# A change to a kernel

A Trainium2 kernel in raw Bass for eight cores. Each change is traced through the code before it is run; then its result is given, and at the end why.

## The reference

~~~python
import numpy as np
import jax
import jax.numpy as jnp
def _softmax(x, axis=-1):
    return jax.nn.softmax(x, axis=axis)
def _gelu(x):
    return jax.nn.gelu(x, approximate=True)
def _silu(x):
    return jax.nn.silu(x)
def _sigmoid(x):
    return jax.nn.sigmoid(x)
def _layernorm(x, axis=-1, eps=1e-05):
    m = jnp.mean(x, axis=axis, keepdims=True)
    v = jnp.var(x, axis=axis, keepdims=True)
    return (x - m) / jnp.sqrt(v + eps)
def _scatter_add(tgt, idx, src, axis=0):
    return tgt.at[idx].add(src)
def _segment_sum(src, seg, n):
    return jax.ops.segment_sum(src, seg, n)
kernel_name = 'mk_cond_resid_d1_seqx_r4_a0b8fd'
def setup_inputs(seed: int=0):
    np.random.seed(seed)
    _w = jnp.asarray
    def _rec_inputs():
        import jax
        import jax.numpy as jnp
        _rk = jax.random.key(seed)
        x = -0.000125 + 0.9999 * jax.random.normal(jax.random.fold_in(_rk, 1), (32, 256, 256), jnp.float32)
        _lenS = 256 - jax.random.randint(jax.random.fold_in(_rk, 7), (32,), 0, max(1, 256 // 4) + 1, jnp.int32)
        _lenS2 = 256 - jax.random.randint(jax.random.fold_in(_rk, 8), (32,), 0, max(1, 256 // 4) + 1, jnp.int32)
        cond_1024 = -0.00493535 + 1.00056 * jax.random.normal(jax.random.fold_in(_rk, 11), (32, 256), jnp.float32)
        return (x, cond_1024)
    x, cond_1024 = _rec_inputs()
    def _L0_cond_setup():
        import jax, jax.numpy as jnp
        import numpy as np
        import math
        N, T, D, H = (64, 128, 256, 256)
        key = jax.random.key(seed)
        k1, k2, k3, k4 = jax.random.split(key, 4)
        x = jax.random.normal(k1, (N, T, D), dtype=jnp.float32)
        h0 = jax.random.normal(k2, (N, H), dtype=jnp.float32)
        Wx = jax.random.normal(k3, (D, 4 * H), dtype=jnp.float32) / math.sqrt(D)
        Wh = jax.random.normal(k4, (H, 4 * H), dtype=jnp.float32) / math.sqrt(H)
        b = jnp.zeros((4 * H,), dtype=jnp.float32)
        return {'x': x, 'h0': h0, 'Wx': Wx, 'Wh': Wh, 'b': b}
    _L0_cond_all = _L0_cond_setup()
    _L0_cond_in = {k: v for k, v in _L0_cond_all.items() if k in ('Wx', 'Wh', 'b')}
    del _L0_cond_all
    return {'x': x, 'cond_1024': cond_1024, 'L0_cond_Wx': _L0_cond_in['Wx'], 'L0_cond_Wh': _L0_cond_in['Wh'], 'L0_cond_b': _L0_cond_in['b']}
def reference(x, cond_1024, L0_cond_Wx, L0_cond_Wh, L0_cond_b):
    import jax
    import jax.numpy as jnp
    def _L0_cond_ref(x, h0, Wx, Wh, b):
        import jax, jax.numpy as jnp
        import numpy as np
        import math
        N, T, D, H = (64, 128, 256, 256)
        Hdim = h0.shape[1]
        xW = jnp.einsum('ntd,dg->ntg', x, Wx) + b
        def step(carry, xw_t):
            prev_h, prev_c = carry
            a = xw_t + prev_h @ Wh
            i = jax.nn.sigmoid(a[:, :Hdim])
            f = jax.nn.sigmoid(a[:, Hdim:2 * Hdim])
            o = jax.nn.sigmoid(a[:, 2 * Hdim:3 * Hdim])
            g = jnp.tanh(a[:, 3 * Hdim:])
            next_c = f * prev_c + i * g
            next_h = o * jnp.tanh(next_c)
            return ((next_h, next_c), next_h)
        c0 = jnp.zeros_like(h0)
        _, hs = jax.lax.scan(step, (h0, c0), jnp.swapaxes(xW, 0, 1))
        return jnp.swapaxes(hs, 0, 1)
    x = x + _L0_cond_ref(x, cond_1024, L0_cond_Wx, L0_cond_Wh, L0_cond_b)
    return x
_drawn_inputs = setup_inputs
def setup_inputs(seed=0):
    import zlib
    import numpy as np
    out = dict(_drawn_inputs(seed))
    spreads = {'L0_cond_b': (0.0, 0.1)}
    factors = {'cond_1024': 4.679}
    for name, (base, spread) in spreads.items():
        noise = np.random.default_rng([zlib.crc32(name.encode()), seed]).standard_normal(out[name].shape)
        drawn = base * np.exp(spread * noise) if base else spread * noise
        out[name] = jnp.asarray(drawn.astype(out[name].dtype))
    for name, factor in factors.items():
        out[name] = (out[name] * factor).astype(out[name].dtype)
    return out
~~~

## The kernel

This version passes the check below.

~~~python
from contextlib import ExitStack
import concourse.bass as bass
from concourse import mybir
F32 = mybir.dt.float32
F16 = mybir.dt.float16
BF16 = mybir.dt.bfloat16
F32R = mybir.dt.float32r
I32 = mybir.dt.int32
ACT = mybir.ActivationFunctionType
ALU = mybir.AluOpType
AX_X = mybir.AxisListType.X
CORES = 8
P = 128
B, T, D, H = 32, 256, 256, 256
GATES = 4
ROWS = B // CORES
SEGMENTS = 16
SEG_LEN = T // SEGMENTS
COLS = SEGMENTS * ROWS
BLOCKS = H // P
REGIONS = GATES * BLOCKS
GATE_I, GATE_F, GATE_O, GATE_G = range(GATES)
ORDER = tuple((gate, m) for m in range(BLOCKS) for gate in (GATE_I, GATE_F, GATE_G)) + ((GATE_O, 0), (GATE_O, 1))
R_IFG = (range(0, 3), range(3, 6))
R_O = range(6, 8)
PARTS = 3
HALF = SEG_LEN // 2
BANKS = 8
GATE_BANKS = 3
TILE_BANKS = BANKS - GATE_BANKS
BANK = 512
WARM_UP = 11
H_SCALE = 2.0 ** 14
W_TOP = 2.0 ** 14
W_LEAST = 2.0 ** -20
EXPONENT = 0x7F800000
TOLERANCE = 2.0 ** -19
PLAN = [(HALF, SEG_LEN), (0, 3 * SEG_LEN // 4), (0, 0), (0, 0)]
GENERAL = [(0, 0)] * SEGMENTS
class Step:
    def __init__(self, t, sweep, place, coarse, opens, last):
        self.t, self.sweep, self.place = t, sweep, place
        self.coarse = coarse
        self.opens = opens
        self.fine = not coarse
        self.last = last
def steps_of(plan, t0, sweep0):
    flat = [(n, place) for n, (first, _) in enumerate(plan) for place in range(first, SEG_LEN)]
    steps = [Step(t0 + at, sweep0 + n, place, place < plan[n][1], place == plan[n][0] and sweep0 + n > 0, n == len(plan) - 1)
             for at, (n, place) in enumerate(flat)]
    for step, after in zip(steps, steps[1:]):
        step.fine = step.fine or not after.coarse
    return steps
MAIN = steps_of(PLAN, 0, 0)
REST = steps_of(GENERAL, len(MAIN), len(PLAN))
FIRST_FINE = next(s.t for s in MAIN if s.fine)
FULL_FROM = {next(s.t for s in MAIN if not s.coarse): REGIONS,
             next(s.t for s in MAIN if not s.coarse and s.place < HALF): 2 * REGIONS}
LAST_SWEEP = len(PLAN) - 1
W_PIECES = 2 * BLOCKS
CUT_BY_DVE = 2
COARSE, FULL = ([(half, r, full) for half in (1, 0) for r in range(REGIONS)] for full in (False, True))
TILES = COARSE + FULL
NUMBER = [(FULL if full else COARSE).index((half, r, full)) + 1 for half, r, full in TILES]
PRODUCTS = [(tile, kind, k) for tile in range(REGIONS, len(TILES)) for kind in (("hi", "lo", "cross") if TILES[tile][2] else ("hi",))
            for k in range(BLOCKS)]
STEP_PRODUCTS = [0,0]+[4]*4+[7]*9+[6]*5+[3]
assert sum(STEP_PRODUCTS) == len(PRODUCTS)
def products_of(t):
    before = sum(STEP_PRODUCTS[:t])
    return PRODUCTS[before:before + STEP_PRODUCTS[t]] if t < len(STEP_PRODUCTS) else []
def tiles_done(t, full):
    return [tile for tile, kind, k in (products_of(t - 1) if t > 0 else [])
            if TILES[tile][2] == full and k == BLOCKS - 1 and kind == ("cross" if full else "hi")]
WHOLE, FEW, REST_OF_HALF = slice(0, HALF), slice(0, HALF // 2), slice(HALF // 2, HALF)
COPIES = {"act": [(0, WHOLE), (1, WHOLE), (4, FEW), (2, WHOLE), (5, FEW), (7, FEW), (6, REST_OF_HALF), (5, REST_OF_HALF), (3, REST_OF_HALF)],
          "dve": [(3, FEW), (6, FEW), (7, REST_OF_HALF), (4, REST_OF_HALF)]}
FIRST_PRODUCTS = [(0, tile) for tile in range(5)] + [(1, 0), (1, 1), (1, 2), (0, 5), (1, 3), (0, 6), (1, 4), (0, 7), (1, 5), (1, 6), (1, 7)]
LATER_COARSE = [tile for tile in range(REGIONS, len(TILES)) if not TILES[tile][2]]
for tile in LATER_COARSE:
    COPIES["act" if NUMBER[tile] % 2 else "dve"].append((tile, WHOLE))
COARSE_FROM = {1: (range(REGIONS), FEW), HALF // 2: (range(REGIONS), REST_OF_HALF), HALF: (LATER_COARSE, WHOLE)}
STORE_ENDS = (4, 8, 12, 14, 15, 16)
def lstm_residual(nc, x, h0, Wx, Wh, bias, eye, out):
    ctx = ExitStack()
    with ctx:
        def sb(name, shape, dt=F32):
            return ctx.enter_context(nc.sbuf_tensor(name, shape, dt))
        def sem(name):
            return ctx.enter_context(nc.semaphore(name))
        wx_raw = sb("wx_raw", [P, BLOCKS, REGIONS, P])
        wx_hi = sb("wx_hi", [P, BLOCKS, REGIONS, P], F32R)
        wx_lo = sb("wx_lo", [P, BLOCKS, REGIONS, P], F32R)
        wh_raw = sb("wh_raw", [P, BLOCKS, REGIONS, P])
        wh_hi = sb("wh_hi", [P, BLOCKS, REGIONS, P], F16)
        wh_lo = sb("wh_lo", [P, BLOCKS, REGIONS, P], F16)
        bias_sb = sb("bias_sb", [P, REGIONS])
        eye_sb = sb("eye_sb", [P, P])
        eye_scaled = sb("eye_scaled", [P, P], F32R)
        eye_coarse = sb("eye_coarse", [P, P], BF16)
        w_max_of = sb("w_max_of", [P, W_PIECES + 1])
        w_max = sb("w_max", [P, 1])
        w_all_max = sb("w_all_max", [P, 1])
        w_pow2 = sb("w_pow2", [P, 1])
        w_inv = sb("w_inv", [P, 1])
        w_scale = sb("w_scale", [P, 1])
        w_unscale = sb("w_unscale", [P, 1])
        full_scale = sb("full_scale", [P, 1])
        un_scale = sb("un_scale", [P, 1])
        h0_sb = sb("h0_sb", [P, BLOCKS * ROWS])
        h0_scaled = sb("h0_scaled", [P, BLOCKS * ROWS])
        h0_rest = sb("h0_rest", [P, BLOCKS * ROWS])
        h0_parts = sb("h0_parts", [P, PARTS, BLOCKS * ROWS], BF16)
        x_sb = sb("x_sb", [P, SEG_LEN, BLOCKS, COLS])
        x_hi = sb("x_hi", [P, BLOCKS, SEG_LEN, COLS], F32R)
        x_lo = sb("x_lo", [P, BLOCKS, SEG_LEN, COLS], F32R)
        xw_coarse = sb("xw_coarse", [P, SEG_LEN, REGIONS, COLS], F16)
        xw_hi = sb("xw_hi", [P, SEG_LEN, REGIONS, COLS], F32R)
        xw_lo = sb("xw_lo", [P, SEG_LEN, REGIONS, COLS], F32R)
        y_sb = sb("y_sb", [P, SEG_LEN, BLOCKS, COLS])
        h_hi = sb("h_hi", [P, BLOCKS, ROWS + COLS], F16)
        h_lo = sb("h_lo", [P, BLOCKS, ROWS + COLS], F16)
        c = sb("c", [P, BLOCKS, ROWS + COLS])
        h_f32 = [sb(f"h_f32_{s}", [P, SEG_LEN, BLOCKS, COLS]) for s in range(2)]
        sig_if = sb("sig_if", [P, BLOCKS, 2, COLS])
        prod = sb("prod", [P, BLOCKS, 2, COLS])
        tanh_g = sb("tanh_g", [P, BLOCKS, COLS])
        sig_o = sb("sig_o", [P, BLOCKS, COLS])
        tanh_c = sb("tanh_c", [P, BLOCKS, COLS])
        c_before = sb("c_before", [P, BLOCKS, COLS])
        apart = sb("apart", [P, 2, BLOCKS, COLS - ROWS])
        agrees = sb("agrees", [P, 2, BLOCKS, COLS - ROWS])
        below = sb("below", [P, 2, BLOCKS, COLS - ROWS])
        all_agree = sb("all_agree", [P, 1], BF16)
        ones = sb("ones", [P, BANK], BF16)
        verdict = sb("verdict", [1, 1], I32)
        table = sb("table", [1, 1])
        psum = ctx.enter_context(nc.psum_tensor("psum", [P, BANKS, BANK], F32))
        s_wx = [sem(f"wx{k}_loaded") for k in range(BLOCKS)]
        s_wh = [[sem(f"wh{k}{part}_loaded") for part in range(2)] for k in range(BLOCKS)]
        s_x = [sem(f"x{half}_loaded") for half in range(2)]
        s_bias = sem("bias_loaded")
        s_small = sem("eye_h0_loaded")
        s_ones = sem("ones_ready")
        s_zero = sem("states_zeroed")
        s_wmax = sem("w_max_ready")
        s_all_max = sem("w_all_max_ready")
        s_scale = sem("scale_steps")
        s_eye_coarse = sem("eye_coarse_ready")
        s_eye = sem("eye_scaled_ready")
        s_wxhi = {e: sem(f"wx_hi_by_{e}") for e in ("dve", "act")}
        s_wxlo = sem("wx_lo_ready")
        s_whi = {e: sem(f"wh_hi_by_{e}") for e in ("dve", "act")}
        s_wscaled = sem("wh_scaled")
        s_wlo = sem("wh_lo_ready")
        s_h0 = sem("h0_split_steps")
        s_xhi = [[sem(f"x_hi{half}{k}_ready") for k in range(BLOCKS)] for half in range(2)]
        s_xlo = [sem(f"x_lo{half}_ready") for half in range(2)]
        s_coarse_tile = sem("coarse_projection_in_psum")
        s_coarse = {e: sem(f"xw_coarse_by_{e}") for e in COPIES}
        s_tile = sem("projection_in_psum")
        s_xwhi = sem("xw_hi_ready")
        s_xwlo = sem("xw_lo_ready")
        s_ifg = [sem(f"ifg{m}_in_psum") for m in range(BLOCKS)]
        s_o = sem("o_in_psum")
        s_tanh_g = [sem(f"tanh_g{m}_ready") for m in range(BLOCKS)]
        s_sig_if = [sem(f"sig_if{m}_ready") for m in range(BLOCKS)]
        s_sig_o = sem("sig_o_ready")
        s_tanh_c = [sem(f"tanh_c{m}_ready") for m in range(BLOCKS)]
        s_prod = [sem(f"prod{m}_ready") for m in range(BLOCKS)]
        s_c = [sem(f"c{m}_ready") for m in range(BLOCKS)]
        s_hi = [sem(f"h_hi{m}_ready") for m in range(BLOCKS)]
        s_h = [sem(f"h_f32_{m}_ready") for m in range(BLOCKS)]
        s_lo = [sem(f"h_lo{m}_ready") for m in range(BLOCKS)]
        s_before = sem("c_before_ready")
        s_y = sem("y_ready")
        s_stored = sem("y_stored")
        s_check = sem("comparison_steps")
        s_count = sem("agreeing_partitions_counted")
        s_verdict = sem("verdict_ready")
        block = ctx.enter_context(nc.Block())
        N_STORES = len(STORE_ENDS)
        def own(tile, m):
            return tile[:, m, ROWS:ROWS + COLS]
        def gate_psum(bank):
            return psum[:, bank, 0:3 * COLS]
        def tile_psum(tile):
            bank = tile if tile < REGIONS else GATE_BANKS + tile % TILE_BANKS
            return psum[:, bank].rearrange("p (l c) -> p l c", c=COLS)
        def coarse_copied(engine, tiles, part):
            for by, copies in COPIES.items():
                counts = [n + 1 for n, (tile, piece) in enumerate(copies) if tile in tiles and piece.start < part.stop and part.start < piece.stop]
                if counts:
                    engine.wait_ge(s_coarse[by], counts[-1])
        def coarse_copy(tile, part):
            half, r, full = TILES[tile]
            return xw_coarse[:, places(half), r][:, part], tile_psum(tile)[:, part]
        def full_copied(engine, count):
            engine.wait_ge(s_xwlo, count)
        def places(half):
            return slice(half * HALF, (half + 1) * HALF)
        def gate_blocks(part):
            return slice(part * REGIONS // 2, (part + 1) * REGIONS // 2)
        def if_disagree(engine):
            engine.wait_ge(s_verdict, 1)
            agreeing = engine.value_load(verdict[0:1, 0:1], min_val=0, max_val=P)
            return engine.If(agreeing < P)
        @block.sync
        def _(sp):
            sp.dma_start(wx_raw[:, 0], Wx[:, 0]).then_inc(s_wx[0], 16)
            sp.dma_start(x_sb[:, places(1)], x[:, places(1)]).then_inc(s_x[1], 16)
            sp.dma_start(wx_raw[:, 1], Wx[:, 1]).then_inc(s_wx[1], 16)
            sp.dma_start(bias_sb[:, :], bias).then_inc(s_bias, 16)
            for k in range(BLOCKS):
                for part in range(2):
                    sp.dma_start(wh_raw[:, k, gate_blocks(part)], Wh[:, k, gate_blocks(part)]).then_inc(s_wh[k][part], 16)
            sp.dma_start(eye_sb[:, :], eye).then_inc(s_small, 16)
            sp.dma_start(h0_sb[:, :], h0).then_inc(s_small, 16)
            sp.dma_start(x_sb[:, places(0)], x[:, places(0)]).then_inc(s_x[0], 16)
            def store_all(y_before, stores_before):
                start = 0
                for end in STORE_ENDS:
                    sp.wait_ge(s_y, y_before + end)
                    sp.dma_start(out[:, start:end], y_sb[:, start:end]).then_inc(s_stored, 16)
                    start = end
                sp.wait_ge(s_stored, 16 * (stores_before + N_STORES))
            store_all(0, 0)
            with if_disagree(sp):
                store_all(SEG_LEN, N_STORES)
            sp.nop()
        @block.gpsimd
        def _(pool):
            nc.gpsimd.memset(h_hi[:].bitcast(I32), 0).then_inc(s_zero, 1)
            nc.gpsimd.memset(h_lo[:].bitcast(I32), 0).then_inc(s_zero, 1)
            nc.gpsimd.memset(c[:], 0.0).then_inc(s_zero, 1)
            def rest_x(half):
                for k in range(BLOCKS):
                    pool.wait_ge(s_xhi[half][k], 1)
                    nc.gpsimd.tensor_tensor(x_lo[:, k, places(half)], x_sb[:, places(half), k], x_hi[:, k, places(half)].bitcast(F32),
                                            ALU.subtract).then_inc(s_xlo[half], 1)
            def rest_wx(k):
                pool.wait_ge(s_wxhi["dve"], k + 1)
                if k:
                    pool.wait_ge(s_wxhi["act"], 1)
                nc.gpsimd.tensor_tensor(wx_lo[:, k], wx_raw[:, k], wx_hi[:, k].bitcast(F32), ALU.subtract).then_inc(s_wxlo, 1)
            for k in range(BLOCKS):
                rest_wx(k)
            pool.wait_ge(s_wmax, W_PIECES + 2)
            nc.gpsimd.partition_all_reduce(w_all_max[:, :], w_max[:, :], P, bass.bass_isa.ReduceOp.max).then_inc(s_all_max, 1)
            pool.wait_ge(s_small, 16 * 2)
            pool.wait_ge(s_scale, 4)
            nc.gpsimd.tensor_scalar(eye_coarse[:, :], eye_sb[:, :], full_scale[:, 0:1], None, ALU.mult).then_inc(s_eye_coarse, 1)
            pool.wait_ge(s_x[0], 16)
            nc.gpsimd.tensor_copy(x_hi[:, 1, places(0)], x_sb[:, places(0), 1]).then_inc(s_xhi[0][1], 1)
            pool.wait_ge(s_scale, 6)
            nc.gpsimd.tensor_scalar(h0_scaled[:, :], h0_sb[:, :], w_unscale[:, 0:1], None, ALU.mult).then_inc(s_h0, 1)
            pool.wait_ge(s_h0, 1)
            nc.gpsimd.tensor_copy(h0_parts[:, 0], h0_scaled[:, :]).then_inc(s_h0, 1)
            pool.wait_ge(s_h0, 2)
            nc.gpsimd.tensor_tensor(h0_rest[:, :], h0_scaled[:, :], h0_parts[:, 0], ALU.subtract).then_inc(s_h0, 1)
            pool.wait_ge(s_h0, 3)
            nc.gpsimd.tensor_copy(h0_parts[:, 1], h0_rest[:, :]).then_inc(s_h0, 1)
            pool.wait_ge(s_h0, 4)
            nc.gpsimd.tensor_tensor(h0_parts[:, 2], h0_rest[:, :], h0_parts[:, 1], ALU.subtract).then_inc(s_h0, 1)
            rest_x(1)
            rest_x(0)
            for k in range(BLOCKS):
                pool.wait_ge(s_whi["dve"], k + 1)
                if k:
                    pool.wait_ge(s_whi["act"], 1)
                nc.gpsimd.tensor_scalar(wh_raw[:, k], wh_raw[:, k], w_scale[:, 0:1], None, ALU.mult).then_inc(s_wscaled, 1)
                pool.wait_ge(s_wscaled, k + 1)
                nc.gpsimd.tensor_tensor(wh_lo[:, k], wh_raw[:, k], wh_hi[:, k], ALU.subtract).then_inc(s_wlo, 1)
            def run(steps):
                for s in steps:
                    number = s.t - FIRST_FINE + 1
                    h_of = h_f32[s.sweep % 2][:, s.place]
                    if s.fine:
                        pool.wait_ge(s_tanh_c[0], s.t + 1)
                        nc.gpsimd.tensor_tensor(h_of[:, 0], sig_o[:, 0], tanh_c[:, 0], ALU.mult).then_inc(s_h[0], 1)
                    if s.last:
                        pool.wait_ge(s_h[0], number)
                        pool.wait_ge(s_h[1], number)
                        nc.gpsimd.tensor_tensor(y_sb[:, s.place], h_of, x_sb[:, s.place], ALU.add).then_inc(s_y, 1)
            last_opens = next(s.t for s in MAIN if s.sweep == LAST_SWEEP)
            run(MAIN[:last_opens])
            for m in range(BLOCKS):
                pool.wait_ge(s_c[m], last_opens)
                nc.gpsimd.tensor_copy(c_before[:, m], own(c, m)).then_inc(s_before, 1)
            run(MAIN[last_opens:])
            with if_disagree(pool):
                pool.wait_ge(s_stored, 16 * N_STORES)
                run(REST)
            pool.nop()
        @block.scalar
        def _(act):
            act.wait_ge(s_ones, 1)
            nc.scalar.activation(table[:, :], ones[0:1, 0:1], ACT.Sigmoid)
            def cut_coarse(tile, part):
                r = TILES[tile][1]
                act.wait_ge(s_coarse_tile, NUMBER[tile])
                to, projection = coarse_copy(tile, part)
                nc.scalar.activation(to, projection, ACT.Identity, bias=bias_sb[:, r:r + 1]).then_inc(s_coarse["act"], 1)
            def first_gate(out, r, function):
                act.wait_ge(s_coarse_tile, r + 1)
                return nc.scalar.activation(out, tile_psum(r)[:, 0], function, bias=bias_sb[:, r:r + 1])
            def cut_tile(tile):
                half, r, full = TILES[tile]
                act.wait_ge(s_tile, NUMBER[tile])
                nc.scalar.activation(xw_hi[:, places(half), r], tile_psum(tile),
                                     ACT.Identity, bias=bias_sb[:, r:r + 1]).then_inc(s_xwhi, 1)
            act.wait_ge(s_x[1], 16)
            nc.scalar.activation(x_hi[:, 1, places(1)], x_sb[:, places(1), 1], ACT.Copy).then_inc(s_xhi[1][1], 1)
            act.wait_ge(s_wx[1], 16)
            nc.scalar.activation(wx_hi[:, 1, gate_blocks(1)], wx_raw[:, 1, gate_blocks(1)], ACT.Copy).then_inc(s_wxhi["act"], 1)
            act.wait_ge(s_bias, 16)
            first_gate(sig_if[:, 0, 0], R_IFG[0][0], ACT.Sigmoid).then_inc(s_sig_if[0], 1)
            cut_coarse(0, WHOLE)
            first_gate(tanh_g[:, 0], R_IFG[0][2], ACT.Tanh).then_inc(s_tanh_g[0], 1)
            cut_coarse(1, WHOLE)
            first_gate(sig_if[:, 1, 0], R_IFG[1][0], ACT.Sigmoid).then_inc(s_sig_if[1], 1)
            first_gate(tanh_g[:, 1], R_IFG[1][2], ACT.Tanh).then_inc(s_tanh_g[1], 1)
            first_gate(sig_o[:, 0], R_O[0], ACT.Sigmoid)
            first_gate(sig_o[:, 1], R_O[1], ACT.Sigmoid).then_inc(s_sig_o, 1)
            cut_coarse(4, FEW)
            cut_coarse(2, WHOLE)
            for m in range(BLOCKS):
                act.wait_ge(s_c[m], 1)
                nc.scalar.activation(tanh_c[:, m], own(c, m), ACT.Tanh).then_inc(s_tanh_c[m], 1)
            cut_coarse(5, FEW)
            cut_coarse(7, FEW)
            act.wait_ge(s_scale, 3)
            nc.scalar.activation(wh_hi[:, 1, CUT_BY_DVE:], wh_raw[:, 1, CUT_BY_DVE:], ACT.Copy, scale=w_scale[:, 0:1]).then_inc(s_whi["act"], 1)
            act.wait_ge(s_scale, 5)
            unscale = act.alloc_register("unscale")
            act.reg_load(unscale, un_scale[0:1, 0:1].bitcast(I32))
            def run(steps):
                for s in steps:
                    t = s.t
                    for m in range(BLOCKS):
                        act.wait_ge(s_ifg[m], t)
                        nc.scalar.activation(sig_if[:, m].rearrange("p f c -> p (f c)"), gate_psum(m)[:, 0:2 * COLS],
                                             ACT.Sigmoid, scale=unscale).then_inc(s_sig_if[m], 1)
                        nc.scalar.activation(tanh_g[:, m], gate_psum(m)[:, 2 * COLS:3 * COLS], ACT.Tanh,
                                             scale=unscale).then_inc(s_tanh_g[m], 1)
                    act.wait_ge(s_o, t)
                    nc.scalar.activation(sig_o[:].rearrange("p m c -> p (m c)"), gate_psum(BLOCKS)[:, 0:2 * COLS],
                                         ACT.Sigmoid, scale=unscale).then_inc(s_sig_o, 1)
                    for m in range(BLOCKS):
                        act.wait_ge(s_c[m], t + 1)
                        nc.scalar.activation(tanh_c[:, m], own(c, m), ACT.Tanh).then_inc(s_tanh_c[m], 1)
                    if t == 1:
                        cut_coarse(6, REST_OF_HALF)
                        cut_coarse(5, REST_OF_HALF)
                    if t == 2:
                        cut_coarse(3, REST_OF_HALF)
                        nc.scalar.activation(eye_scaled[:, :], eye_sb[:, :], ACT.Copy, scale=full_scale[:, 0:1]).then_inc(s_eye, 1)
                    for tile in tiles_done(t, full=False):
                        if (tile, WHOLE) in COPIES["act"]:
                            cut_coarse(tile, WHOLE)
                    for tile in tiles_done(t, full=True):
                        cut_tile(tile)
            run(MAIN[1:])
            with if_disagree(act):
                run(REST)
            act.nop()
        @block.tensor
        def _(pe):
            def keep_warm(count):
                for _ in range(count):
                    nc.tensor.matmul(psum[:, 0], ones[:, 0:P], ones[:, :], start=True, stop=True, skip_group_check=True)
            def product(to, weights, r, inputs, half, k, start=False):
                return nc.tensor.matmul(to, weights[:, k, r], inputs[:, k, places(half)], start=start, stop=False, skip_group_check=True)
            def take_bank(tile):
                before = tile - TILE_BANKS if tile >= REGIONS + TILE_BANKS else GATE_BANKS + tile % TILE_BANKS
                if TILES[before][2]:
                    full_copied(pe, NUMBER[before])
                else:
                    coarse_copied(pe, (before,), WHOLE)
            def high_product(tile, k):
                half, r, full = TILES[tile]
                pe.wait_ge(s_wxhi["dve"], k + 1)
                if k:
                    pe.wait_ge(s_wxhi["act"], 1)
                pe.wait_ge(s_xhi[half][k], 1)
                return product(tile_psum(tile), wx_hi, r, x_hi, half, k, start=(k == 0))
            def initial(tile, parts_and_weights):
                pe.wait_ge(s_h0, 2 + PARTS)
                for k in range(BLOCKS):
                    for parts, w in parts_and_weights:
                        for part in range(parts):
                            done = nc.tensor.matmul(tile_psum(tile)[:, 0, 0:ROWS], w[:, k, TILES[tile][1]],
                                                    h0_parts[:, part, k * ROWS:(k + 1) * ROWS], start=False, stop=False,
                                                    skip_group_check=True)
                return done
            def project(tile, kind, k):
                half, r, full = TILES[tile]
                if kind == "hi":
                    if k == 0:
                        take_bank(tile)
                    done = high_product(tile, k)
                elif kind == "lo":
                    pe.wait_ge(s_xlo[half], k + 1)
                    done = product(tile_psum(tile), wx_hi, r, x_lo, half, k)
                else:
                    pe.wait_ge(s_wxlo, k + 1)
                    done = product(tile_psum(tile), wx_lo, r, x_hi, half, k)
                if k == BLOCKS - 1 and kind == ("cross" if full else "hi"):
                    if half == 0 and not full:
                        done = initial(tile, ((1, wh_hi),))
                    elif half == 0:
                        pe.wait_ge(s_wlo, BLOCKS)
                        done = initial(tile, ((PARTS, wh_hi), (PARTS - 1, wh_lo)))
                    done.then_inc(s_tile if full else s_coarse_tile, 1)
            def inject(s):
                parts = ((eye_coarse, xw_coarse),) if s.coarse else ((eye_scaled, xw_hi), (eye_scaled, xw_lo))
                if s.t in COARSE_FROM:
                    coarse_copied(pe, *COARSE_FROM[s.t])
                if s.t in FULL_FROM:
                    pe.wait_ge(s_eye, 1)
                    full_copied(pe, FULL_FROM[s.t])
                for bank, regions in enumerate((*R_IFG, R_O)):
                    pe.wait_ge(s_sig_o if regions is R_O else s_tanh_g[bank], s.t)
                    for n, (eye_part, part) in enumerate(parts):
                        nc.tensor.matmul(gate_psum(bank)[:, 0:len(regions) * COLS], eye_part[:, :],
                                         part[:, s.place, regions[0]:regions[-1] + 1].rearrange("p r c -> p (r c)"),
                                         start=(n == 0), stop=False, skip_group_check=True)
            def gates(s, bank, k, weights, state):
                start = 0 if s.opens else ROWS
                for at, r in enumerate((*R_IFG, R_O)[bank]):
                    done = nc.tensor.matmul(gate_psum(bank)[:, at * COLS:(at + 1) * COLS], weights[:, k, r], state[:, k, start:start + COLS],
                                            start=False, stop=False, skip_group_check=True)
                return done
            def high(s, bank, k):
                done = gates(s, bank, k, wh_hi, h_hi)
                return done if s.coarse else gates(s, bank, k, wh_lo, h_hi)
            def low(s, bank, k):
                return gates(s, bank, k, wh_hi, h_lo)
            def run(steps):
                IFG0, IFG1, O = range(GATE_BANKS)
                for at, s in enumerate(steps):
                    t = s.t
                    pe.wait_ge(s_hi[0], t)
                    high(s, IFG0, 0)
                    high(s, IFG1, 0)
                    pe.wait_ge(s_hi[1], t)
                    done = high(s, IFG0, 1)
                    if not s.coarse:
                        gates(s, IFG1, 1, wh_hi, h_hi)
                        pe.wait_ge(s_lo[0], t - FIRST_FINE)
                        low(s, IFG0, 0)
                        pe.wait_ge(s_lo[1], t - FIRST_FINE)
                        done = low(s, IFG0, 1)
                    done.then_inc(s_ifg[0], 1)
                    if s.coarse:
                        done = high(s, IFG1, 1)
                    else:
                        gates(s, IFG1, 1, wh_lo, h_hi)
                        low(s, IFG1, 0)
                        done = low(s, IFG1, 1)
                    done.then_inc(s_ifg[1], 1)
                    for k in range(BLOCKS):
                        done = high(s, O, k)
                        if not s.coarse:
                            done = low(s, O, k)
                    done.then_inc(s_o, 1)
                    if t == 1:
                        pe.wait_ge(s_tanh_g[0], t + 1)
                        keep_warm(WARM_UP // 4)
                    for tile, kind, k in products_of(t):
                        project(tile, kind, k)
                    if at + 1 < len(steps):
                        inject(steps[at + 1])
            pe.wait_ge(s_ones, 1)
            keep_warm(WARM_UP)
            for k, tile in FIRST_PRODUCTS:
                done = high_product(tile, k)
                if k == BLOCKS - 1:
                    done.then_inc(s_coarse_tile, 1)
            coarse_copied(pe, (0,), WHOLE)
            keep_warm(WARM_UP)
            pe.wait_ge(s_eye_coarse, 1)
            inject(MAIN[1])
            pe.wait_ge(s_zero, 3)
            pe.wait_ge(s_whi["dve"], BLOCKS)
            pe.wait_ge(s_whi["act"], 1)
            run(MAIN[1:])
            pe.wait_ge(s_check, 7)
            nc.tensor.matmul(psum[0:1, 0, 0:2], all_agree[:, :], ones[:, 0:2], start=True, stop=True,
                             skip_group_check=True).then_inc(s_count, 1)
            with if_disagree(pe):
                inject(REST[0])
                run(REST)
            pe.nop()
        @block.vector
        def _(dve):
            nc.vector.memset(ones[:, :], 1.0).then_inc(s_ones, 1)
            nc.vector.memset(w_max_of[:, W_PIECES:], W_LEAST).then_inc(s_wmax, 1)
            def copy_coarse(tile, part):
                r = TILES[tile][1]
                dve.wait_ge(s_coarse_tile, NUMBER[tile])
                to, projection = coarse_copy(tile, part)
                nc.vector.tensor_scalar(to, projection, bias_sb[:, r:r + 1], None, ALU.add).then_inc(s_coarse["dve"], 1)
            def rest_tile(tile):
                half, r, full = TILES[tile]
                dve.wait_ge(s_xwhi, NUMBER[tile])
                nc.vector.scalar_tensor_tensor(xw_lo[:, places(half), r], tile_psum(tile), bias_sb[:, r:r + 1],
                                               xw_hi[:, places(half), r].bitcast(F32), ALU.add, ALU.subtract).then_inc(s_xwlo, 1)
            dve.wait_ge(s_wx[0], 16)
            nc.vector.tensor_copy(wx_hi[:, 0], wx_raw[:, 0]).then_inc(s_wxhi["dve"], 1)
            dve.wait_ge(s_x[1], 16)
            nc.vector.tensor_copy(x_hi[:, 0, places(1)], x_sb[:, places(1), 0]).then_inc(s_xhi[1][0], 1)
            dve.wait_ge(s_wx[1], 16)
            nc.vector.tensor_copy(wx_hi[:, 1, gate_blocks(0)], wx_raw[:, 1, gate_blocks(0)]).then_inc(s_wxhi["dve"], 1)
            for k in range(BLOCKS):
                for part in range(2):
                    dve.wait_ge(s_wh[k][part], 16)
                    at = 2 * k + part
                    nc.vector.tensor_reduce(w_max_of[:, at:at + 1], wh_raw[:, k, gate_blocks(part)].rearrange("p r n -> p (r n)"),
                                            AX_X, ALU.max, apply_absolute_value=True).then_inc(s_wmax, 1)
            dve.wait_ge(s_wmax, W_PIECES + 1)
            nc.vector.tensor_reduce(w_max[:, :], w_max_of[:, :], AX_X, ALU.max).then_inc(s_wmax, 1)
            dve.wait_ge(s_bias, 16)
            dve.wait_ge(s_zero, 3)
            for m in range(BLOCKS):
                dve.wait_ge(s_sig_if[m], 1)
                dve.wait_ge(s_tanh_g[m], 1)
                nc.vector.tensor_tensor(own(c, m), sig_if[:, m, 0], tanh_g[:, m], ALU.mult).then_inc(s_c[m], 1)
            copy_coarse(3, FEW)
            def first_h(m):
                dve.wait_ge(s_tanh_c[m], 1)
                nc.vector.scalar_tensor_tensor(own(h_hi, m), sig_o[:, m], H_SCALE, tanh_c[:, m], ALU.mult, ALU.mult).then_inc(s_hi[m], 1)
            dve.wait_ge(s_all_max, 1)
            nc.vector.tensor_scalar(w_pow2[:, :].bitcast(I32), w_all_max[:, :].bitcast(I32), EXPONENT, None,
                                    ALU.bitwise_and).then_inc(s_scale, 1)
            first_h(0)
            dve.wait_ge(s_scale, 1)
            nc.vector.reciprocal(w_inv[:, :], w_pow2[:, :]).then_inc(s_scale, 1)
            first_h(1)
            dve.wait_ge(s_scale, 2)
            nc.vector.tensor_scalar(w_scale[:, :], w_inv[:, :], W_TOP, None, ALU.mult).then_inc(s_scale, 1)
            nc.vector.tensor_scalar(full_scale[:, :], w_inv[:, :], W_TOP * H_SCALE, None, ALU.mult).then_inc(s_scale, 1)
            nc.vector.tensor_scalar(un_scale[:, :], w_pow2[:, :], 1.0 / (W_TOP * H_SCALE), None, ALU.mult).then_inc(s_scale, 1)
            nc.vector.tensor_scalar(w_unscale[:, :], w_pow2[:, :], 1.0 / W_TOP, None, ALU.mult).then_inc(s_scale, 1)
            dve.wait_ge(s_scale, 3)
            nc.vector.tensor_scalar(wh_hi[:, 0], wh_raw[:, 0], w_scale[:, 0:1], None, ALU.mult).then_inc(s_whi["dve"], 1)
            nc.vector.tensor_scalar(wh_hi[:, 1, :CUT_BY_DVE], wh_raw[:, 1, :CUT_BY_DVE], w_scale[:, 0:1], None,
                                    ALU.mult).then_inc(s_whi["dve"], 1)
            copy_coarse(6, FEW)
            def high_h(s, m):
                nc.vector.scalar_tensor_tensor(own(h_hi, m), sig_o[:, m], H_SCALE, tanh_c[:, m], ALU.mult, ALU.mult).then_inc(s_hi[m], 1)
            def full_h(s, m):
                nc.vector.tensor_tensor(h_f32[s.sweep % 2][:, s.place, m], sig_o[:, m], tanh_c[:, m], ALU.mult).then_inc(s_h[m], 1)
            def low_h(s, m):
                dve.wait_ge(s_h[m], s.t - FIRST_FINE + 1)
                dve.wait_ge(s_hi[m], s.t + 1)
                nc.vector.scalar_tensor_tensor(own(h_lo, m), h_f32[s.sweep % 2][:, s.place, m], H_SCALE, own(h_hi, m),
                                               ALU.mult, ALU.subtract).then_inc(s_lo[m], 1)
            def run(steps):
                for s in steps:
                    t = s.t
                    state = slice(0, COLS) if s.opens else slice(ROWS, ROWS + COLS)
                    I, F = range(2)
                    def forget(m):
                        dve.wait_ge(s_sig_if[m], t + 1)
                        dve.wait_ge(s_c[m], t)
                        nc.vector.tensor_tensor(prod[:, m, F], sig_if[:, m, F], c[:, m, state], ALU.mult).then_inc(s_prod[m], 1)
                    def enter(m):
                        dve.wait_ge(s_tanh_g[m], t + 1)
                        nc.vector.tensor_tensor(prod[:, m, I], sig_if[:, m, I], tanh_g[:, m], ALU.mult).then_inc(s_prod[m], 1)
                    def next_c(m):
                        if s.sweep == LAST_SWEEP and s.opens:
                            dve.wait_ge(s_before, m + 1)
                        dve.wait_ge(s_prod[m], 2 * t)
                        nc.vector.tensor_tensor(own(c, m), prod[:, m, I], prod[:, m, F], ALU.add).then_inc(s_c[m], 1)
                    forget(0)
                    enter(0)
                    forget(1)
                    if s.coarse:
                        enter(1)
                        next_c(0)
                    else:
                        next_c(0)
                        enter(1)
                    next_c(1)
                    if s is MAIN[-1]:
                        break
                    dve.wait_ge(s_tanh_c[0], t + 1)
                    high_h(s, 0)
                    dve.wait_ge(s_tanh_c[1], t + 1)
                    high_h(s, 1)
                    if s.fine:
                        full_h(s, 1)
                    if s.fine:
                        low_h(s, 0)
                    if s.fine:
                        low_h(s, 1)
                    if t == 1:
                        copy_coarse(7, REST_OF_HALF)
                        dve.wait_ge(s_x[0], 16)
                        nc.vector.tensor_copy(x_hi[:, 0, places(0)], x_sb[:, places(0), 0]).then_inc(s_xhi[0][0], 1)
                    if t == 2:
                        copy_coarse(4, REST_OF_HALF)
                    for tile in tiles_done(t, full=False):
                        if (tile, WHOLE) in COPIES["dve"]:
                            copy_coarse(tile, WHOLE)
                    for tile in tiles_done(t - 1, full=True):
                        rest_tile(tile)
            run(MAIN[1:])
            end = MAIN[-1]
            kept = slice(0, COLS - ROWS)
            dve.wait_ge(s_c[BLOCKS - 1], end.t + 1)
            nc.vector.tensor_tensor(apart[:, 0], c[:, :, ROWS:COLS], c_before[:, :, kept], ALU.subtract).then_inc(s_check, 1)
            dve.wait_ge(s_check, 1)
            nc.vector.tensor_scalar(below[:, 0], apart[:, 0], TOLERANCE, None, ALU.is_le).then_inc(s_check, 1)
            dve.wait_ge(s_tanh_c[1], end.t + 1)
            full_h(end, 1)
            dve.wait_ge(s_check, 2)
            nc.vector.scalar_tensor_tensor(agrees[:, 0], apart[:, 0], -TOLERANCE, below[:, 0], ALU.is_ge, ALU.mult).then_inc(s_check, 1)
            for m in range(BLOCKS):
                dve.wait_ge(s_h[m], end.t - FIRST_FINE + 1)
            nc.vector.tensor_tensor(apart[:, 1], h_f32[end.sweep % 2][:, end.place, :, kept],
                                    h_f32[1 - end.sweep % 2][:, end.place, :, kept], ALU.subtract).then_inc(s_check, 1)
            dve.wait_ge(s_check, 4)
            nc.vector.tensor_scalar(below[:, 1], apart[:, 1], TOLERANCE, None, ALU.is_le).then_inc(s_check, 1)
            dve.wait_ge(s_check, 5)
            nc.vector.scalar_tensor_tensor(agrees[:, 1], apart[:, 1], -TOLERANCE, below[:, 1], ALU.is_ge, ALU.mult).then_inc(s_check, 1)
            dve.wait_ge(s_check, 6)
            nc.vector.tensor_reduce(all_agree[:, :], agrees[:].rearrange("p a m c -> p (a m c)"), AX_X, ALU.min).then_inc(s_check, 1)
            dve.wait_ge(s_count, 1)
            nc.vector.tensor_copy(verdict[:, :], psum[0:1, 0, 0:1]).then_inc(s_verdict, 1)
            with if_disagree(dve):
                for m in range(BLOCKS):
                    high_h(end, m)
                    low_h(end, m)
                run(REST)
            dve.nop()
def core_program(nc, shapes):
    names = {n: nc.dram_tensor(n, shape, F32, kind="ExternalInput").ap() for n, shape in shapes.items()}
    y = nc.dram_tensor("y", [P, SEG_LEN, BLOCKS, COLS], F32, kind="ExternalOutput").ap()
    lstm_residual(nc, names["x"], names["h0"], names["Wx"], names["Wh"], names["bias"], names["eye"], y)
def kernel(x, cond_1024, L0_cond_Wx, L0_cond_Wh, L0_cond_b):
    import numpy as np
    import concourse.bacc as bacc
    from concourse.bass_utils import run_bass_kernel_spmd
    g, m = (list(v) for v in zip(*ORDER))
    def weights(w):
        w = np.asarray(w).reshape(BLOCKS, P, GATES, BLOCKS, P)[:, :, g, m]
        return np.ascontiguousarray(w.transpose(1, 0, 2, 3))
    x = np.asarray(x)
    h0 = np.asarray(cond_1024)
    wx, wh = weights(L0_cond_Wx), weights(L0_cond_Wh)
    bias = np.ascontiguousarray(np.asarray(L0_cond_b).reshape(GATES, BLOCKS, P)[g, m].T)
    eye = np.eye(P, dtype=np.float32)
    in_maps = []
    for core in range(CORES):
        rows = slice(core * ROWS, (core + 1) * ROWS)
        xc = x[rows].reshape(ROWS, SEGMENTS, SEG_LEN, BLOCKS, P).transpose(4, 2, 3, 1, 0).reshape(P, SEG_LEN, BLOCKS, COLS)
        hc = h0[rows].reshape(ROWS, BLOCKS, P).transpose(2, 1, 0).reshape(P, BLOCKS * ROWS)
        in_maps.append({"x": np.ascontiguousarray(xc), "h0": np.ascontiguousarray(hc),
                        "Wx": wx, "Wh": wh, "bias": bias, "eye": eye})
    nc = bacc.Bacc("TRN2", target_bir_lowering=False, num_devices=1)
    core_program(nc, {name: a.shape for name, a in in_maps[0].items()})
    res = run_bass_kernel_spmd(nc, in_maps, core_ids=list(range(CORES)))
    y = np.empty(x.shape, dtype=np.float32)
    for core in range(CORES):
        yc = res.results[core]["y"].reshape(P, SEG_LEN, BLOCKS, SEGMENTS, ROWS)
        y[core * ROWS:(core + 1) * ROWS] = yc.transpose(4, 3, 1, 2, 0).reshape(ROWS, T, D)
    return y
~~~

## The check

Each version is built for the chip and then run in the instruction-level simulator with its race detector on. The run must end, and the outputs must be finite and agree with the reference within bounds. A version can fail by a data race, a semaphore race, a deadlock, NaN or inf, wrong values, a read of memory that it has not written, or a refusal by the build. The simulator fills memory that was never written with NaN and refuses most reads of bytes that still belong to an earlier tile. The race detector takes semaphore waits and drains, with what follows from them, as order. Queue order serves between TensorE's matmuls and transposes, except in the row-tile case below; on another engine it does not order a compute instruction's write after an earlier compute instruction's read, whatever the distance. It also counts as data races, when nothing orders them, two engines on one PSUM bank and 32-partition quadrant, reads included; two matmuls from different row tiles of one tiling mode into one bank and quadrant; and two Pool instructions in which different Q7 cores both read or both write the same 16 partitions, the cores being counted from each operand's start partition. A wait on an engine's compute instruction covers its earlier compute instructions. Most reads of SBUF or PSUM bytes last written under another tensor's name are refused, padding included.

## Change 1, to the kernel above

~~~diff
--- before.py
+++ after.py
@@ -29,7 +29,9 @@
 GATE_BANKS = 3
 TILE_BANKS = BANKS - GATE_BANKS
 BANK = 512
-WARM_UP = 11
+WARM_UP = 28
+BRIDGE = (3, 8)
+TOP_BANK = 1
 H_SCALE = 2.0 ** 14
 W_TOP = 2.0 ** 14
 W_LEAST = 2.0 ** -20
@@ -100,7 +102,8 @@
         eye_coarse = sb("eye_coarse", [P, P], BF16)
         w_max_of = sb("w_max_of", [P, W_PIECES + 1])
         w_max = sb("w_max", [P, 1])
-        w_all_max = sb("w_all_max", [P, 1])
+        row_pow2 = sb("row_pow2", [P, 1])
+        top_pow2 = sb("top_pow2", [1, 1])
         w_pow2 = sb("w_pow2", [P, 1])
         w_inv = sb("w_inv", [P, 1])
         w_scale = sb("w_scale", [P, 1])
@@ -140,11 +143,14 @@
         s_wh = [[sem(f"wh{k}{part}_loaded") for part in range(2)] for k in range(BLOCKS)]
         s_x = [sem(f"x{half}_loaded") for half in range(2)]
         s_bias = sem("bias_loaded")
-        s_small = sem("eye_h0_loaded")
+        s_small = sem("h0_loaded")
+        s_eye_in = sem("eye_loaded")
         s_ones = sem("ones_ready")
         s_zero = sem("states_zeroed")
         s_wmax = sem("w_max_ready")
-        s_all_max = sem("w_all_max_ready")
+        s_row = sem("row_powers_in_one_row")
+        s_row_max = sem("largest_row_power_ready")
+        s_all_max = sem("largest_power_in_all_rows")
         s_scale = sem("scale_steps")
         s_eye_coarse = sem("eye_coarse_ready")
         s_eye = sem("eye_scaled_ready")
@@ -211,10 +217,10 @@
             sp.dma_start(x_sb[:, places(1)], x[:, places(1)]).then_inc(s_x[1], 16)
             sp.dma_start(wx_raw[:, 1], Wx[:, 1]).then_inc(s_wx[1], 16)
             sp.dma_start(bias_sb[:, :], bias).then_inc(s_bias, 16)
+            sp.dma_start(eye_sb[:, :], eye).then_inc(s_eye_in, 16)
             for k in range(BLOCKS):
                 for part in range(2):
                     sp.dma_start(wh_raw[:, k, gate_blocks(part)], Wh[:, k, gate_blocks(part)]).then_inc(s_wh[k][part], 16)
-            sp.dma_start(eye_sb[:, :], eye).then_inc(s_small, 16)
             sp.dma_start(h0_sb[:, :], h0).then_inc(s_small, 16)
             sp.dma_start(x_sb[:, places(0)], x[:, places(0)]).then_inc(s_x[0], 16)
             def store_all(y_before, stores_before):
@@ -245,14 +251,10 @@
                 nc.gpsimd.tensor_tensor(wx_lo[:, k], wx_raw[:, k], wx_hi[:, k].bitcast(F32), ALU.subtract).then_inc(s_wxlo, 1)
             for k in range(BLOCKS):
                 rest_wx(k)
-            pool.wait_ge(s_wmax, W_PIECES + 2)
-            nc.gpsimd.partition_all_reduce(w_all_max[:, :], w_max[:, :], P, bass.bass_isa.ReduceOp.max).then_inc(s_all_max, 1)
-            pool.wait_ge(s_small, 16 * 2)
-            pool.wait_ge(s_scale, 4)
-            nc.gpsimd.tensor_scalar(eye_coarse[:, :], eye_sb[:, :], full_scale[:, 0:1], None, ALU.mult).then_inc(s_eye_coarse, 1)
             pool.wait_ge(s_x[0], 16)
             nc.gpsimd.tensor_copy(x_hi[:, 1, places(0)], x_sb[:, places(0), 1]).then_inc(s_xhi[0][1], 1)
-            pool.wait_ge(s_scale, 6)
+            pool.wait_ge(s_small, 16)
+            pool.wait_ge(s_scale, 5)
             nc.gpsimd.tensor_scalar(h0_scaled[:, :], h0_sb[:, :], w_unscale[:, 0:1], None, ALU.mult).then_inc(s_h0, 1)
             pool.wait_ge(s_h0, 1)
             nc.gpsimd.tensor_copy(h0_parts[:, 0], h0_scaled[:, :]).then_inc(s_h0, 1)
@@ -331,7 +333,7 @@
             cut_coarse(7, FEW)
             act.wait_ge(s_scale, 3)
             nc.scalar.activation(wh_hi[:, 1, CUT_BY_DVE:], wh_raw[:, 1, CUT_BY_DVE:], ACT.Copy, scale=w_scale[:, 0:1]).then_inc(s_whi["act"], 1)
-            act.wait_ge(s_scale, 5)
+            act.wait_ge(s_scale, 6)
             unscale = act.alloc_register("unscale")
             act.reg_load(unscale, un_scale[0:1, 0:1].bitcast(I32))
             def run(steps):
@@ -369,6 +371,8 @@
             def keep_warm(count):
                 for _ in range(count):
                     nc.tensor.matmul(psum[:, 0], ones[:, 0:P], ones[:, :], start=True, stop=True, skip_group_check=True)
+            def top_half(tile):
+                return tile[:].bitcast(BF16).rearrange("p (n h) -> p h n", h=2)[:, 1]
             def product(to, weights, r, inputs, half, k, start=False):
                 return nc.tensor.matmul(to, weights[:, k, r], inputs[:, k, places(half)], start=start, stop=False, skip_group_check=True)
             def take_bank(tile):
@@ -466,7 +470,7 @@
                     done.then_inc(s_o, 1)
                     if t == 1:
                         pe.wait_ge(s_tanh_g[0], t + 1)
-                        keep_warm(WARM_UP // 4)
+                        keep_warm(BRIDGE[0])
                     for tile, kind, k in products_of(t):
                         project(tile, kind, k)
                     if at + 1 < len(steps):
@@ -477,8 +481,16 @@
                 done = high_product(tile, k)
                 if k == BLOCKS - 1:
                     done.then_inc(s_coarse_tile, 1)
-            coarse_copied(pe, (0,), WHOLE)
-            keep_warm(WARM_UP)
+            coarse_copied(pe, (0, TOP_BANK), WHOLE)
+            keep_warm(BRIDGE[0])
+            pe.wait_ge(s_eye_in, 16)
+            pe.wait_ge(s_wmax, W_PIECES + 3)
+            nc.tensor.matmul(psum[0:1, TOP_BANK, 0:P], top_half(row_pow2)[:, 0:1], top_half(eye_sb)[:, 0:P], start=True, stop=True,
+                             skip_group_check=True).then_inc(s_row, 1)
+            pe.wait_ge(s_row_max, 1)
+            nc.tensor.matmul(psum[:, TOP_BANK, P:P + 1], ones[0:1, 0:P], top_half(top_pow2)[:, 0:1], start=False, stop=True,
+                             skip_group_check=True).then_inc(s_all_max, 1)
+            keep_warm(BRIDGE[1])
             pe.wait_ge(s_eye_coarse, 1)
             inject(MAIN[1])
             pe.wait_ge(s_zero, 3)
@@ -512,41 +524,52 @@
             nc.vector.tensor_copy(x_hi[:, 0, places(1)], x_sb[:, places(1), 0]).then_inc(s_xhi[1][0], 1)
             dve.wait_ge(s_wx[1], 16)
             nc.vector.tensor_copy(wx_hi[:, 1, gate_blocks(0)], wx_raw[:, 1, gate_blocks(0)]).then_inc(s_wxhi["dve"], 1)
-            for k in range(BLOCKS):
-                for part in range(2):
-                    dve.wait_ge(s_wh[k][part], 16)
-                    at = 2 * k + part
-                    nc.vector.tensor_reduce(w_max_of[:, at:at + 1], wh_raw[:, k, gate_blocks(part)].rearrange("p r n -> p (r n)"),
-                                            AX_X, ALU.max, apply_absolute_value=True).then_inc(s_wmax, 1)
-            dve.wait_ge(s_wmax, W_PIECES + 1)
-            nc.vector.tensor_reduce(w_max[:, :], w_max_of[:, :], AX_X, ALU.max).then_inc(s_wmax, 1)
-            dve.wait_ge(s_bias, 16)
-            dve.wait_ge(s_zero, 3)
-            for m in range(BLOCKS):
+            def largest(k, part):
+                dve.wait_ge(s_wh[k][part], 16)
+                at = 2 * k + part
+                nc.vector.tensor_reduce(w_max_of[:, at:at + 1], wh_raw[:, k, gate_blocks(part)].rearrange("p r n -> p (r n)"),
+                                        AX_X, ALU.max, apply_absolute_value=True).then_inc(s_wmax, 1)
+            def first_c(m):
                 dve.wait_ge(s_sig_if[m], 1)
                 dve.wait_ge(s_tanh_g[m], 1)
                 nc.vector.tensor_tensor(own(c, m), sig_if[:, m, 0], tanh_g[:, m], ALU.mult).then_inc(s_c[m], 1)
-            copy_coarse(3, FEW)
             def first_h(m):
                 dve.wait_ge(s_tanh_c[m], 1)
                 nc.vector.scalar_tensor_tensor(own(h_hi, m), sig_o[:, m], H_SCALE, tanh_c[:, m], ALU.mult, ALU.mult).then_inc(s_hi[m], 1)
+            largest(0, 0)
+            largest(0, 1)
+            largest(1, 0)
+            dve.wait_ge(s_zero, 3)
+            first_c(0)
+            largest(1, 1)
+            dve.wait_ge(s_wmax, W_PIECES + 1)
+            nc.vector.tensor_reduce(w_max[:, :], w_max_of[:, :], AX_X, ALU.max).then_inc(s_wmax, 1)
+            dve.wait_ge(s_wmax, W_PIECES + 2)
+            nc.vector.tensor_scalar(row_pow2[:, :].bitcast(I32), w_max[:, :].bitcast(I32), EXPONENT, None,
+                                    ALU.bitwise_and).then_inc(s_wmax, 1)
+            first_c(1)
+            dve.wait_ge(s_row, 1)
+            nc.vector.tensor_reduce(top_pow2[:, :], psum[0:1, TOP_BANK, 0:P], AX_X, ALU.max).then_inc(s_row_max, 1)
+            dve.wait_ge(s_bias, 16)
+            copy_coarse(3, FEW)
             dve.wait_ge(s_all_max, 1)
-            nc.vector.tensor_scalar(w_pow2[:, :].bitcast(I32), w_all_max[:, :].bitcast(I32), EXPONENT, None,
-                                    ALU.bitwise_and).then_inc(s_scale, 1)
-            first_h(0)
-            dve.wait_ge(s_scale, 1)
-            nc.vector.reciprocal(w_inv[:, :], w_pow2[:, :]).then_inc(s_scale, 1)
-            first_h(1)
+            nc.vector.tensor_copy(w_pow2[:, :], psum[:, TOP_BANK, P:P + 1]).then_inc(s_scale, 1)
+            nc.vector.reciprocal(w_inv[:, :], psum[:, TOP_BANK, P:P + 1]).then_inc(s_scale, 1)
             dve.wait_ge(s_scale, 2)
             nc.vector.tensor_scalar(w_scale[:, :], w_inv[:, :], W_TOP, None, ALU.mult).then_inc(s_scale, 1)
             nc.vector.tensor_scalar(full_scale[:, :], w_inv[:, :], W_TOP * H_SCALE, None, ALU.mult).then_inc(s_scale, 1)
+            nc.vector.tensor_scalar(w_unscale[:, :], w_pow2[:, :], 1.0 / W_TOP, None, ALU.mult).then_inc(s_scale, 1)
             nc.vector.tensor_scalar(un_scale[:, :], w_pow2[:, :], 1.0 / (W_TOP * H_SCALE), None, ALU.mult).then_inc(s_scale, 1)
-            nc.vector.tensor_scalar(w_unscale[:, :], w_pow2[:, :], 1.0 / W_TOP, None, ALU.mult).then_inc(s_scale, 1)
-            dve.wait_ge(s_scale, 3)
+            dve.wait_ge(s_eye_in, 16)
+            dve.wait_ge(s_scale, 4)
+            nc.vector.tensor_scalar(eye_coarse[:, :], eye_sb[:, :], full_scale[:, 0:1], None, ALU.mult).then_inc(s_eye_coarse, 1)
             nc.vector.tensor_scalar(wh_hi[:, 0], wh_raw[:, 0], w_scale[:, 0:1], None, ALU.mult).then_inc(s_whi["dve"], 1)
             nc.vector.tensor_scalar(wh_hi[:, 1, :CUT_BY_DVE], wh_raw[:, 1, :CUT_BY_DVE], w_scale[:, 0:1], None,
                                     ALU.mult).then_inc(s_whi["dve"], 1)
+            dve.wait_ge(s_sig_o, 1)
             copy_coarse(6, FEW)
+            first_h(0)
+            first_h(1)
             def high_h(s, m):
                 nc.vector.scalar_tensor_tensor(own(h_hi, m), sig_o[:, m], H_SCALE, tanh_c[:, m], ALU.mult, ALU.mult).then_inc(s_hi[m], 1)
             def full_h(s, m):
~~~

### Trace

1. The diff in order.
- Constants: `WARM_UP` 11 to 28, `BRIDGE = (3, 8)`, `TOP_BANK = 1`.
- Buffers: `w_all_max` goes; `row_pow2` [128,1] and `top_pow2` [1,1] come in.
- Semaphores: `s_small` now counts h0 only; `s_eye_in`, `s_row`, `s_row_max` are new.
- sync: the `eye` load moves before the Wh loads.
- gpsimd: the `partition_all_reduce` and the `eye_coarse` scaling go; waits become `s_small` 16 and `s_scale` 5.
- scalar: the wait before `reg_load` becomes `s_scale` 6.
- tensor: `top_half`, a wait on tiles 0 and 1, two small matmuls into bank 1, and new `keep_warm` counts.
- vector: startup is reordered; `row_pow2`, `top_pow2`, `w_pow2`, `w_inv` and `eye_coarse` are made here.

2. Semaphore counts. `s_wmax` gets 1 (memset), 4 (pieces), 1 (`w_max`) and 1 (`row_pow2`), which is 7. The PE waits for `W_PIECES + 3` = 7, so `row_pow2` is complete. `s_scale` runs `w_pow2` 1, `w_inv` 2, `w_scale` 3, `full_scale` 4, `w_unscale` 5, `un_scale` 6. Pool's 5 covers `w_unscale`, ACT's 3 covers `w_scale`, ACT's 6 covers `un_scale`, and DVE's own 4 covers `full_scale`. All of these match.

3. Does a cycle exist? DVE reaches `first_c(0)` after three reductions; ACT's `sig_if[0]` and `tanh_g[0]` need only tiles 0 and 2 and the bias. The PE's wait on tiles 0 and 1 needs ACT counts up to 2, and ACT issues both before it waits for any `s_c`. `first_c(1)` precedes DVE's wait on `s_row`, and `s_row` needs `s_wmax` 7, beside the `eye` load and the wait on tiles 0 and 1. `s_row_max` then releases the PE, and `s_all_max` releases DVE. ACT's `tanh_c` needs only `s_c`. `first_h` at the end needs those `tanh_c`. No cycle.

4. Who still reads bank 1 when the PE reuses it? Tile 1 is copied whole by ACT only. `coarse_copied(pe, (0, TOP_BANK), WHOLE)` waits for act count 2, and none of the `first_gate` calls uses r = 1. The DVE reduction waits for `s_row`, and the second matmul waits for `s_row_max`. The two DVE reads follow `s_all_max`. The PE's later `inject` into bank 1 waits for `s_eye_coarse`, whose producer follows both reads on DVE and a wait for `s_scale` 4. Bank conflicts are closed there.

5. Do ACT and DVE meet in another bank? `copy_coarse(3, FEW)` follows `first_c(1)`, which waited for `s_sig_if[1]`, so ACT's first read of bank 3 is done. `copy_coarse(6, FEW)` comes after the new `dve.wait_ge(s_sig_o, 1)`, which covers ACT's read of bank 6. Order of the DVE copies stays 3, then 6, as `COPIES` counts them.

6. Operands. `top_half` views 4-byte words as bf16 pairs and takes the odd half: sign, exponent and the top mantissa bits. `row_pow2` is a power of two after the mask with `EXPONENT`, so its top half is exact; the eye's 1.0 and 0.0 are exact too. The first product has K=128, M=1, N=128 and puts the 128 row powers into partition 0, columns 0 to 127 of bank 1. The reduction gives `top_pow2` exactly. The second has K=1, M=128, N=1 and writes column 128 on all partitions. The reads of `eye_sb` are behind `s_eye_in` on both engines; ACT's later use follows through `s_scale`.

7. What does column 128 hold when the second matmul runs with `start=False`? Tile 1's products filled bank 1: HALF × COLS = 8 × 64 = 512 columns on 128 partitions. The k = 0 product starts, and k = 1 accumulates. So written bits are set on every column of all four quadrants, and column 128 (place 2 of the second half, column 0) holds the projection x·Wx.

8. Does the row matmul's `start=True` clear them? Its output is `psum[0:1, TOP_BANK, 0:P]`, M = 1. The Trainium skill's PSUM page gives the cleared region as the whole bank times only the 32-partition quadrants the output writes. That is partitions 0 to 31. Partitions 32 to 127 keep their bits at column 128. `keep_warm` writes bank 0 only, so nothing else clears bank 1 in between.

9. The effect: `psum[:, TOP_BANK, P:P + 1]` with `start=False` overwrites on partitions 0 to 31 and adds on 32 to 127. Wh has standard deviation 1/16, so its largest entry among 262,144 is near 0.3 and the power is 0.25. The projection at that column is roughly unit normal. `w_pow2` on partition p ≥ 32 becomes 0.25 + N(0,1), with either sign and not a power of two. `w_inv` reads the same word.

10. Where does this go first? `w_scale` = 16384 / `w_pow2` multiplies row p of Wh into fp16. A row's largest entry is about 0.2. With |`w_pow2`| under 0.05, the result passes 0.2 × 16384 / 0.05 = 65536, above fp16's 65504. The chance is about 0.1 × 0.39 = 0.04 per partition, so 96 partitions give three or four such rows per core. `wh_hi` then holds infinities.

11. Does the infinity stay harmless through a sigmoid? `wh_lo` is `wh_raw` minus `wh_hi`, the opposite infinity. A fine step adds `wh_hi`·h and `wh_lo`·h into one PSUM element, which is NaN. Zero columns of `h_hi` times infinity also give NaN once a sweep opens. Even without overflow the scales differ per row, while ACT's `unscale` comes only from partition 0. The Wh products carry the row scales but are summed over rows, and so would be wrong as well. The comparison of sweeps cannot repair it, since `REST` uses the same weights.

12. Remaining places. `top_pow2` is written before its first read, and `h0` is behind `s_small` 16. SBUF grows by one small buffer. Neither adds a fault.

13. Weighing: order, banks and counts close. The stale written bits in partitions 32 to 127 are met on every schedule, and the fp16 overflow makes non-finite numbers the expected first sign, ahead of finite wrong values.

Verdict before the run: it produces NaN or inf (chance of passing: 4 in 100).

### Result

The version produced NaN or inf.

~~~text
NonfiniteError: wh_hi has 26 nonfinite elements, 0.15869140625%
~~~

## Trying a fix

Steps 7 to 10 found this fault. The 26 nonfinite elements of `wh_hi` are the fp16 overflows of step 10. The stated 0.15869140625% makes the total 16384, likely one 128 by 128 weight block. The second small matmul must overwrite column 128 on all four quadrants.

~~~diff
--- before.py
+++ after.py
@@ -489,5 +489,5 @@
                              skip_group_check=True).then_inc(s_row, 1)
             pe.wait_ge(s_row_max, 1)
-            nc.tensor.matmul(psum[:, TOP_BANK, P:P + 1], ones[0:1, 0:P], top_half(top_pow2)[:, 0:1], start=False, stop=True,
+            nc.tensor.matmul(psum[:, TOP_BANK, P:P + 1], ones[0:1, 0:P], top_half(top_pow2)[:, 0:1], start=True, stop=True,
                              skip_group_check=True).then_inc(s_all_max, 1)
             keep_warm(BRIDGE[1])
~~~

With `start=True` the M=128 output clears the written bits in all four quadrants, so every partition receives the same power of two. The row powers in partition 0 are already reduced, because `s_row_max` comes first, and no later product accumulates onto this bank before `inject` starts it afresh. No count or byte changes. The main remaining risk is a hidden ordering fault in the reordered startup, whose waits close on a recount. Chance of passing: 93 in 100.

The patched version passed the check.

The run confirms the one-flag repair in the simulator (the patched version was not run on a chip). It cures the fault: column 128 is now overwritten on all 128 partitions. The patch adds no wait, gives up no overlap and keeps every part of the change. The code shows no other place to mend: the row matmul's output lies wholly in the one quadrant that its own `start=True` clears.

## Why change 1 failed

The PSUM page of the Trainium skill gives the deciding rule: a first matmul clears the written bits of its bank only on the 32-partition quadrants it writes, and a later one without that flag adds wherever a bit is still set. Before the change `partition_all_reduce` never put the maximum in PSUM, so these lines met no old bits. A chip would be harmed too: the page gives both the region and the adding as measured on trn2 (this kernel: not run there).

The trace in hindsight. The forecast of the trace was right, for the real cause. Steps 7 and 8 decided it, and step 10 carried it to the fp16 overflow; recounted, 0.2 × 16384 / 0.05 = 65536 and 0.1 × 0.39 × 96 is about 3.7 rows. Column 128 = 2 × 64 is place 2, column 0, as stated.

The sizes in steps 9 and 10 were estimates from the input distribution; the message confirms that nonfinite values occur. It stops at `wh_hi`, so the NaN sums of step 11 were not reached. The patched version, which differs in one flag, bears out the order, bank and count checks of steps 2 to 6 in the simulator.

To carry over. When a reused PSUM bank gets a matmul with `start=False`, take each 32-partition quadrant of its output and find the last `start=True` matmul that wrote in that quadrant of the bank. If no transpose of 1- or 2-byte elements has written there since, columns that this matmul or a later one wrote there are added to, and the others are overwritten. A one-row output clears only one quadrant.
